# A change to a kernel

A Trainium2 kernel in raw Bass for eight cores. Each change is traced through the code before it is run; then its result is given, and at the end why.

## The inputs

The reference program's inputs, by name, type and shape, before any split over the cores:

~~~text
x: float32 [2, 1024, 256]
cond_1024: float32 [2, 256]
L0_cond_W: float32 [512, 512]
L0_cond_W_b: float32 [512]
L0_cond_U: float32 [512, 256]
L0_cond_U_b: float32 [256]
L0_attn_Wq: float32 [1024, 128]
L0_attn_Wk: float32 [256, 128]
L0_attn_Wv: float32 [256, 128]
L0_attn_Wo: float32 [256, 1024]
L0_attn_q_phase_angle: float32 [16]
L0_attn_alibi_log_slopes: float32 [16]
L0_cond2_W1: float32 [256, 256]
L0_cond2_b1: float32 [256]
L0_cond2_W2: float32 [256, 256]
L0_cond2_b2: float32 [256]
L0_ffn_Wg: float32 [8, 256]
L0_ffn_bg: float32 [8]
L0_ffn_W1: float32 [8, 64, 256]
L0_ffn_W2: float32 [8, 256, 64]
~~~

## The kernel

This version passes the check below. Parts that the changes do not touch are left out, as marked.

~~~python
from contextlib import ExitStack
import concourse.bass as bass
import numpy as np
from concourse import mybir
F32 = mybir.dt.float32
F16 = mybir.dt.float16
U32 = mybir.dt.uint32
I32 = mybir.dt.int32
ACT = mybir.ActivationFunctionType
ALU = mybir.AluOpType
AX = mybir.AxisListType
P = 128
B, T, D = 2, 1024, 256
CORES = 8
STRIPES = CORES // B
ROWS = T // STRIPES
KT = D // P
G3 = 3 * D
GT = G3 // P
WSCALE = 64.0
# ... lines 21 to 28 stand in the diff
IC = INNER // P
NB = T // P
KEY_CHUNKS = P // STEPS
QW = P // STRIPES
HALF_T = T // 2
SCORE_SCALE = HD ** -0.5
POS_SCALE = 16.0
# ... lines 36 to 42 left out
EXPERTS, RANK = 8, 64
ER = EXPERTS * RANK
MT = ER // P
QB = ROWS // P
FFN_SCALE = 2.0
# ... lines 48 to 50 left out
def build(nc, ins, out):
    with ExitStack() as ctx:
        def sb(name, shape, dt=F32):
            return ctx.enter_context(nc.sbuf_tensor(name, shape, dt))
        kept = Kept()
        kept.ident = sb("ident", [P, P])
        kept.ident16 = sb("ident16", [P, P], F16)
        kept.big_ident, kept.ident_by_key = sb("big_ident", [P, P], F16), sb("ident_by_key", [P, P], F16)
        kept.hist_hi, kept.hist_lo = (sb(name, [P, KT, NB, STEPS, KEY_CHUNKS], F16) for name in ("hist_hi", "hist_lo"))
        kept.stripe_is = sb("stripe_is", [P, STRIPES])
        kept.x_rows = sb("x_rows", [P, KT, ROWS])
        kept.wq_hi, kept.wq_lo = sb("wq_hi", [P, INNER], F16), sb("wq_lo", [P, INNER], F16)
        kept.wkv_hi, kept.wkv_lo = sb("wkv_hi", [P, 2, GROUPS * HD], F16), sb("wkv_lo", [P, 2, GROUPS * HD], F16)
        kept.woT_hi, kept.woT_lo = sb("woT_hi", [P, IC, D], F16), sb("woT_lo", [P, IC, D], F16)
        kept.w1_hi, kept.w1_lo = sb("w1_hi", [P, KT, ER], F16), sb("w1_lo", [P, KT, ER], F16)
        kept.wg_hi, kept.wg_lo = sb("wg_hi", [P, KT, EXPERTS], F16), sb("wg_lo", [P, KT, EXPERTS], F16)
        kept.w2T_hi, kept.w2T_lo = sb("w2T_hi", [P, MT, D], F16), sb("w2T_lo", [P, MT, D], F16)
        kept.bg_wide = sb("bg_wide", [P, EXPERTS])
        kept.gate = sb("gate", [P, KT])
        kept.spread = sb("spread", [64, ER], F16)
        kept.expert_no = sb("expert_no", [P, EXPERTS])
        kept.mask_q = sb("mask_q", [P, P], F16)
        kept.mask_k = sb("mask_k", [P, QW], F16)
        kept.wo_raw, kept.w1_raw, kept.w2_raw = sb("wo_raw", [P, IC, D]), sb("w1_raw", [P, KT, ER]), sb("w2_raw", [P, MT, D])
        kept.wg_raw = sb("wg_raw", [P, KT, EXPERTS])
        kept.select = sb("select", [P, STRIPES, P], F16)
        kept.q_a = sb("q_a", [P, GROUPS, NB, REP, QW], F16)
        kept.k_a = sb("k_a", [P, GROUPS, T], F16)
        kept.v_hi, kept.v_lo = sb("v_hi", [P, NB, GROUPS, 2 * HD], F16), sb("v_lo", [P, NB, GROUPS, 2 * HD], F16)
# ... lines 80 to 83 left out
def gru_phase(nc, ctx, sems, ins, kept):
    def sb(name, shape, dt=F32):
        return ctx.enter_context(nc.sbuf_tensor(name, shape, dt))
    def sem(name):
        return sems.enter_context(nc.semaphore(name))
    w_hi, w_lo = sb("w_hi", [P, 2 * KT, G3], F16), sb("w_lo", [P, 2 * KT, G3], F16)
    bias = sb("bias", [P, GT])
    scaled_bias = sb("scaled_bias", [P, GT])
# ... lines 92 to 98 stand in the diff
    t32, t_hi, t_lo = sb("t32", wide), sb("t_hi", wide, F16), sb("t_lo", wide, F16)
# ... lines 100 to 127 stand in the diff
    x_in = [sem(f"x_in{c}") for c in range(2)]
    w_in = [[sem(f"w_in{n}_{part}") for part in ("W", "U")] for n in range(2)]
    angle_in, slope_in, small_in, bias_in, h0_in, wq_in, tables_in, stripe_in, rest_in, cond_in, late_in, ident_in, keys_in = (
        sem(name) for name in ("angle_in", "slope_in", "small_in", "bias_in", "h0_in", "wq_in", "tables_in", "stripe_in", "rest_in", "cond_in", "late_in", "ident_in", "keys_in"))
    warm_set, bias_set = sem("warm_set"), sem("bias_set")
    x_hi_set, x_split = [sem(f"x_hi_set{c}") for c in range(2)], sem("x_split")
    w_hi_set, w_split = sem("w_hi_set"), sem("w_split")
    xp_sums, xp_hi_set, xp_split = sem("xp_sums"), sem("xp_hi_set"), sem("xp_split")
    angles_set, sines_set, prepared, rotated = sem("angles_set"), sem("sines_set"), sem("prepared"), sem("rotated")
    slope_exp_set, part_hi_set = sem("slope_exp_set"), sem("part_hi_set")
    layer_sums, layer_act, layer_h = sem("layer_sums"), sem("layer_act"), sem("layer_h")
    start_set = sem("start_set")
    t_hi_set, t_lo_set, uh_hi_set, uh_lo_set = sem("t_hi_set"), sem("t_lo_set"), sem("uh_hi_set"), sem("uh_lo_set")
    rh_hi_set, rh_lo_set = sem("rh_hi_set"), sem("rh_lo_set")
    r_sum, u_sum, c_sum_set = sem("r_sum"), sem("u_sum"), sem("c_sum_set")
    r_set, u_set, c_set = sem("r_set"), sem("u_set"), sem("c_set")
    rh32_set, uh32_set, t32_set, h32_set = sem("rh32_set"), sem("uh32_set"), sem("t32_set"), sem("h32_set")
# ... lines 145 to 150 stand in the diff
    HALF_STEPS, HALF_CHUNKS = STEPS // 2, CHUNKS // 2
    R, U, C = 0, 1, 2
    LAYER_AT = 3
    early = [(wkv_raw[:, n, :], kept.wkv_hi[:, n, :], kept.wkv_lo[:, n, :]) for n in range(2)]
    for n in range(2):
        half, cols = slice(HEADS // 2 * n, HEADS // 2 * (n + 1)), slice(512 * n, 512 * (n + 1))
        early += [(wq_turned[:, half, :, :].rearrange("p h d x -> p (h d x)"), kept.wq_hi[:, cols], kept.wq_lo[:, cols])]
    TURNED = 2
    late = [(kept.wg_raw[:, :, :], kept.wg_hi[:, :, :])]
    late += [(kept.w1_raw[:, k, :], kept.w1_hi[:, k, :]) for k in range(KT)]
    late += [(kept.wo_raw[:, c:c + 2, :], kept.woT_hi[:, c:c + 2, :]) for c in range(0, IC, 2)]
    late += [(kept.w2_raw[:, c:c + 2, :], kept.w2T_hi[:, c:c + 2, :]) for c in range(0, MT, 2)]
    def in_blocks(state):
        return state.rearrange("p k (b j) -> p k b j", j=KEY_CHUNKS)
    def by_head(a, n):
# ... lines 166 to 171 stand in the diff
        more = engine.value_load(unsettled[0:1, 0:1], min_val=0, max_val=P)
        with engine.If(more > 0):
            with engine.Fori(0, 2 * CHUNKS):
                again = engine.value_load(unsettled[0:1, 0:1], min_val=0, max_val=P)
                with engine.If(again > 0):
                    one_pass()
                    engine.wait_ge(verdict[name], 1)
                    engine.sem_inc(verdict[name], -1)
# ... lines 180 to 184 left out
    def _(sp):
# ... lines 186 to 221 left out
    def _(pool):
        G = nc.gpsimd
        done = 0
        def step(op):
            nonlocal done
            op.then_inc(prepared, 1)
            done += 1
            pool.wait_ge(prepared, done)
# ... lines 230 to 232 left out
        for part in TURN:
# ... lines 234 to 268 left out
        def slopes():
# ... lines 270 to 272 left out
            rest, part = slope_rest[64:67, :], slope_part[64:67, :, :]
# ... lines 274 to 281 left out
            for j in range(HEADS // 2):
                g, first = divmod(2 * j, REP)
# ... lines 284 to 291 left out
        for j, (raw, hi, lo) in enumerate(early):
            pool.wait_ge(part_hi_set, j + 1)
            step(G.tensor_tensor(lo, raw, hi, ALU.subtract))
        pool.wait_ge(layer_act, 1)
        G.tensor_tensor(c_h[:, :], c_sum[:, :], c_sig[:, :], ALU.mult).then_inc(layer_h, 1)
        pool.wait_ge(layer_act, 2)
        step(G.tensor_scalar(kept.gate[:, :], kept.gate[:, :], 1.0, None, ALU.add))
        def history():
            for q in range(STEPS):
# ... lines 301 to 307 stand in the diff
        A = nc.scalar.activation
        act.dma_start(bias[:, :], ins["gru_bias"]).then_inc(bias_in, 16)
        act.dma_start(slope[64:67, :], ins["log_slope"].broadcast_to((3, HEADS))).then_inc(slope_in, 16)
        for name, at, part_in in zip(("W", "U"), W_PARTS, w_in[0]):
            act.dma_start(w_raw[:, 0:KT, at], ins[name][0:KT * P, :].rearrange("(k p) n -> p k n", p=P)).then_inc(part_in, 16)
        act.dma_start(h0T[:, :], ins["cond"]).then_inc(h0_in, 16)
        def weights_high(n, part):
            at = W_PARTS[part]
# ... lines 316 to 355 left out
        def layer(n, to):
# ... lines 357 to 359 left out
            for m in range(KT):
                if n == 0:
                    A(c_sum[:, m:m + 1], side_bank[:, m:m + 1], ACT.Identity, bias=c_bias[:, n, m:m + 1])
                last = A(to[:, m:m + 1], side_bank[:, m:m + 1], ACT.Sigmoid, bias=c_bias[:, n, m:m + 1])
            last.then_inc(layer_act, 1)
        def keep(q):
            act.wait_ge(h32_set, q + 1)
            A(kept.hist_hi[:, :, :, q, :], in_blocks(h32[q % 2][:, :, :]), ACT.Copy).then_inc(hist_hi_set, 1)
        def from_zero(l):
            act.wait_ge(u_sum, 1)
# ... lines 370 to 376 stand in the diff
            for q in range(cold, count):
                l = first + q
                act.wait_ge(r_sum, q + 1 - cold)
                A(r_gate[:, :, :], sums(r_bank, l), ACT.Sigmoid, scale=1 / WSCALE).then_inc(r_set, 1)
                act.wait_ge(u_sum, q + 1)
                A(u_not[q % 2][:, :, :], sums(u_bank, l), ACT.Sigmoid, scale=-1 / WSCALE)
                A(u_gate[q % 3][:, :, :], sums(u_bank, l), ACT.Sigmoid, scale=1 / WSCALE).then_inc(u_set, 1)
                act.wait_ge(c_sum_set, q + 1)
# ... lines 385 to 407 stand in the diff
        V = nc.vector
        def weights_low(n, part):
            at = W_PARTS[part]
            for k in range(KT * n, KT * (n + 1)):
                dve.wait_ge(w_hi_set, 2 * KT * n + KT * part + k % KT + 1)
                V.scalar_tensor_tensor(out=w_lo[:, k, at], in0=w_raw[:, k, at], scalar=WSCALE, in1=w_hi[:, k, at],
                                       op0=ALU.mult, op1=ALU.subtract).then_inc(w_split, 1)
# ... lines 415 to 441 left out
        def warm_up():
            last = WARM - 1
# ... lines 444 to 446 left out
            for q in range(1, WARM):
                before = h32[(q - 1) % 2][:, :, :]
# ... lines 449 to 460 left out
                V.tensor_tensor(t32[:, :, :], cand, u_not[q % 2][:, :, :], ALU.mult).then_inc(t32_set, 1)
                dve.wait_ge(uh32_set, q)
                dve.wait_ge(t32_set, q)
                if q < last:
                    V.tensor_tensor(h32[q % 2][:, :, :], t32[:, :, :], uh32[:, :, :], ALU.add).then_inc(h32_set, 1)
            V.tensor_tensor(t_hi[:, :, 1:CHUNKS], t32[:, :, 0:CHUNKS - 1], uh32[:, :, 0:CHUNKS - 1], ALU.add).then_inc(t_hi_set, 1)
            V.tensor_tensor(starts[0][:, :, 1:CHUNKS], t32[:, :, 0:CHUNKS - 1], uh32[:, :, 0:CHUNKS - 1], ALU.add).then_inc(start_set, 1)
            dve.sem_inc(c_set, -WARM)
# ... lines 469 to 475 stand in the diff
                if q:
                    dve.wait_ge(h32_set, q)
                dve.wait_ge(r_set, q + 1)
                V.tensor_tensor(rh_hi[:, :, :], r_gate[:, :, :], before, ALU.mult).then_inc(rh_hi_set, 1)
                if precise:
                    V.tensor_tensor(rh32[:, :, :], r_gate[:, :, :], before, ALU.mult).then_inc(rh32_set, 1)
                    dve.wait_ge(rh32_set, q + 1)
                    V.tensor_tensor(rh_lo[:, :, :], rh32[:, :, :], rh_hi[:, :, :], ALU.subtract).then_inc(rh_lo_set, 1)
                dve.wait_ge(u_set, q + 1)
                if q < last:
                    V.tensor_tensor(uh_hi[:, :, :], u_gate[q % 3][:, :, :], before, ALU.mult).then_inc(uh_hi_set, 1)
                V.tensor_tensor(uh32[:, :, :], u_gate[q % 3][:, :, :], before, ALU.mult).then_inc(uh32_set, 1)
                if precise and q < last:
                    dve.wait_ge(uh32_set, q + 1)
                    V.tensor_tensor(uh_lo[:, :, :], uh32[:, :, :], uh_hi[:, :, :], ALU.subtract).then_inc(uh_lo_set, 1)
                dve.wait_ge(c_set, q + 1)
                not_u = u_not[q % 2][:, :, :]
                if q < last:
                    V.tensor_tensor(t_hi[:, :, :], cand, not_u, ALU.mult).then_inc(t_hi_set, 1)
                V.tensor_tensor(t32[:, :, :], cand, not_u, ALU.mult).then_inc(t32_set, 1)
                dve.wait_ge(uh32_set, q + 1)
                dve.wait_ge(t32_set, q + 1)
                if precise and q < last:
# ... lines 499 to 504 stand in the diff
                        dve.wait_ge(decay_set, q - 1)
                    V.tensor_tensor(decay[:, :, :], decay[:, :, :] if q > 1 else u_gate[0][:, :, :], u_gate[q % 3][:, :, :], ALU.mult).then_inc(decay_set, 1)
            dve.wait_ge(h32_set, STEPS)
        def take_off(precise):
            for counted_up in (r_set, u_set, c_set, h32_set, uh32_set, t32_set):
                dve.sem_inc(counted_up, -STEPS)
            if precise:
# ... lines 512 to 518 stand in the diff
            dve.wait_ge(moved, moves + 1)
# ... lines 520 to 545 stand in the diff
            dve.wait_ge(verdict["dve"], 1)
            for name in ("pe", "act", "pool"):
                dve.sem_inc(verdict[name], 1)
# ... lines 549 to 554 stand in the diff
            dve.wait_ge(compared, 1)
            V.tensor_copy(t_hi[:, :, :], starts[-1][:, :, :]).then_inc(compared, 1)
            dve.wait_ge(compared, 2)
            dve.sem_inc(compared, -2)
            V.tensor_tensor(t_lo[:, :, :], starts[-1][:, :, :], t_hi[:, :, :], ALU.subtract).then_inc(t_lo_set, 1)
# ... lines 560 to 570 stand in the diff
        MM = nc.tensor.matmul
        def keep_warm(count):
            for _ in range(count):
                MM(banks[0][0:HD, 0:GROUPS * HD], kept.v_hi[:, 0, 0, HD:2 * HD], kept.v_hi[:, 0, :, HD:2 * HD], start=True, stop=True)
        pe.wait_ge(warm_set, 1)
        pe.wait_ge(x_in[0], 16)
        keep_warm(36)
# ... lines 578 to 591 left out
        pe.wait_ge(w_split, 4 * KT)
        pe.wait_ge(ident_in, 32)
        pe.wait_ge(xp_split, len(units))
        def input_parts(quad, inputs):
            for g, bank in enumerate((r_bank, u_bank, c_bank)):
                for m in range(KT):
# ... lines 598 to 610 stand in the diff
            for n in range(count):
                MM(dst[:, n % KT, :], w_hi[:, KT, g * D:g * D + P], zeros[:, :], start=False, stop=True, skip_group_check=True)
        def take(work, count):
            for _, _mm in zip(range(count), work):
                pass
# ... lines 616 to 628 stand in the diff
                    ahead = input_parts(l // QUAD + 1, inputs) if l + QUAD < STEPS else iter(())
                if q > cold:
                    pe.wait_ge(uh_hi_set, q - cold)
                    products(r_bank, l, R, uh_hi, both)
                    products(u_bank, l, U, uh_hi, both)
                    if precise:
                        pe.wait_ge(uh_lo_set, q)
# ... lines 636 to 658 left out
                take(ahead, share - share // 2)
                take(beside, 1)
            pe.sem_inc(t_hi_set, cold - count)
            pe.sem_inc(rh_hi_set, cold - count)
            pe.sem_inc(uh_hi_set, 1 + cold - count)
            if precise:
# ... lines 665 to 670 stand in the diff
            for n, (w, rhs) in enumerate(((c1T, h0T), (c2T, c_h))):
                if n == 0:
                    pe.wait_ge(cond_in, COND)
                    pe.wait_ge(h0_in, 16)
                else:
                    yield
# ... lines 677 to 684 left out
        def check():
            pe.wait_ge(counted, 1)
            pe.sem_inc(counted, -1)
            MM(side_bank[0:1, 0:1], apart[:, :], ones[:, :], start=True, stop=True).then_inc(verdict["dve"], 1)
        def last_pass():
            one_pass(True)
            check()
# ... lines 692 to 699 stand in the diff
        until_settled(pe, "pe", last_pass)
def attention_phase(nc, ctx, sems, out, kept):
    def sb(name, shape, dt=F32):
        return ctx.enter_context(nc.sbuf_tensor(name, shape, dt))
    def sem(name):
        return sems.enter_context(nc.semaphore(f"att_{name}"))
    ident, ident16, big_ident, ident_by_key = kept.ident, kept.ident16, kept.big_ident, kept.ident_by_key
    q_a, k_a, v_hi, v_lo = kept.q_a, kept.k_a, kept.v_hi, kept.v_lo
    q_b, k_b = sb("q_b", [P, GROUPS, NB, REP, QW], F16), sb("k_b", [P, GROUPS, T], F16)
    hist_hi, hist_lo = kept.hist_hi, kept.hist_lo
# ... lines 710 to 718 left out
    share = [sb(f"share{i}", [P, 2, P]) for i in range(2)]
# ... lines 720 to 726 left out
    first, second, either, lead, weight = (sb(name, [P, QB, EXPERTS]) for name in ("first", "second", "either", "lead", "weight"))
# ... lines 728 to 733 left out
    banks = [ctx.enter_context(nc.psum_tensor(f"att_bank{i}", [P, 512], F32)) for i in range(8)]
# ... lines 735 to 754 left out
    HALF_NB = NB // 2
# ... lines 756 to 762 left out
    SIDE_BANK = [4, 5, 6, 7, 5, 6, 7, 6, 7, 6, 7, 4]
# ... lines 764 to 773 left out
    beside = [[] for _ in tiles]
    before_tiles = [("max", i) for i in range(HALF_NB)] + [("row", 0)]
    for n, count in enumerate((3, 3, 2, 0, 1, 1, 2, 1, 1, 1, 1, 1, 1, 2) + (1,) * PER_GROUP * (GROUPS - 2)):
        done = HALF_NB + sum(op == "max" for ops in beside for op, _ in ops)
# ... lines 778 to 784 left out
    def max_width(i):
        _, qb, c = maxima[i]
        return min(HALF_T, P * (qb + 1 - HALF_NB * c))
    def first_block(t):
        _, half, kb = tiles[t]
# ... lines 790 to 799 left out
    def _(sp):
# ... lines 801 to 805 left out
    def _(pool):
        G = nc.gpsimd
# ... lines 808 to 832 left out
        for _ in late:
            pass
    @block.scalar
    def _(act):
        A = nc.scalar.activation
        A(table_out[:, :], ident[:, 0:1], ACT.Exp)
        def side_high(j):
            kind, n, c = sides[j]
            bank = banks[SIDE_BANK[j]]
            act.wait_ge(side_sums, j + 1)
            if kind == "v":
                A(v_hi[:, 2 * n:2 * n + 2, :, 0:HD], bank[:, :].rearrange("p (a g d) -> p a g d", a=2, g=GROUPS), ACT.Copy,
                  scale=1 / WSCALE).then_inc(side_hi, 1)
            else:
                for e in range(2):
# ... lines 848 to 850 left out
                    else:
                        A(q_a[0:HD, n, :, e:REP:2, :], rows.rearrange("p (b a i) -> p b a i", a=2, b=NB), ACT.Copy,
                          scale=1 / WSCALE).then_inc(side_hi, 1)
# ... lines 854 to 912 left out
    def _(dve):
        V = nc.vector
# ... lines 915 to 918 left out
        def side_low(j):
            kind, n, c = sides[j]
            bank = banks[SIDE_BANK[j]]
            at = slice(HALF_T * c, HALF_T * (c + 1))
            for e in range(PARTS[kind]):
                dve.wait_ge(side_hi, parts_before[j] + e + 1)
                if kind == "v":
                    to, of, high = v_lo[:, 2 * n:2 * n + 2, :, 0:HD], bank[:, :].rearrange("p (a g d) -> p a g d", a=2, g=GROUPS), v_hi[:, 2 * n:2 * n + 2, :, 0:HD]
                elif kind == "k":
                    to, of, high = k_b[0:HD, 2 * n + e, at], bank[HD * e:HD * (e + 1), :], k_a[0:HD, 2 * n + e, at]
                else:
                    to, of, high = (q_b[HD:P, n, :, e:REP:2, :],
# ... lines 931 to 950 left out
        def take(ops):
            for op, i in ops:
                if op == "max":
                    maximum(i)
                    if i + 1 in max_before:
                        peaks(max_before.index(i + 1) - 1)
        def normalize(g, half, steps=range(4)):
# ... lines 958 to 1006 left out
        V.scalar_tensor_tensor(out=logits[:, :, :], in0=l_bank[:, 0:QB * EXPERTS].rearrange("p (q e) -> p q e", q=QB), scalar=1 / WSCALE,
                               in1=kept.bg_wide[:, :].rearrange("p (a e) -> p a e", a=1).broadcast_to((P, QB, EXPERTS)),
                               op0=ALU.mult, op1=ALU.add).then_inc(router, 1)
        dve.wait_ge(router, 1)
        for q in range(QB):
            last = V.max(top[:, q, :], logits[:, q, :])
# ... lines 1013 to 1015 left out
        for q in range(QB):
            last = V.max_index(top_no[:, q, :], top[:, q, :], logits[:, q, :])
# ... lines 1018 to 1021 left out
        for q in range(QB):
            for n, to in enumerate((first, second)):
                last = V.tensor_scalar(to[:, q, :], kept.expert_no[:, :], top_no32[:, q, n:n + 1], FFN_SCALE / 2, ALU.is_equal, ALU.mult)
# ... lines 1025 to 1030 left out
        for to, done in ((weight_split16[:, :, 0:EXPERTS], weight_hi_set), (weight, weight_hi_set)):
# ... lines 1032 to 1052 left out
        MM, turn = nc.tensor.matmul, nc.tensor.transpose
# ... lines 1054 to 1159 left out
        def take(ops):
            for op, i in ops:
                (maximum if op == "max" else row)(i)
        def keep_warm(count, bank=s_bank[1]):
# ... lines 1164 to 1233 left out
    key_rows = np.zeros((P - HD, T), np.float16)
    key_rows[0:3] = POS_SCALE * np.arange(T)
    key_rows[32] = PEAK_SCALE
# ... lines 1237 to 1265 left out
    for core in range(CORES):
# ... lines 1267 to 1271 left out
    for core in range(CORES):
# ... lines 1273 to 1275 left out
~~~

## The check

Each version is built for the chip and then run in the instruction-level simulator with its race detector on. The run must end, and the outputs must be finite and agree with the reference within bounds. A version can fail by a data race, a semaphore race, a deadlock, NaN or inf, wrong values, a read of memory that it has not written, or a refusal by the build. The simulator fills memory that was never written with NaN and refuses most reads of bytes that still belong to an earlier tile.

## Change 1, to the kernel above

~~~diff
--- before.py
+++ after.py
@@ -21,8 +21,10 @@
 STEPS = 16
 CHUNKS = T // STEPS
 QUAD = 4
-WARM = 4
+WARM = 8
 AGREE = 2.0 ** -18
+SMALL = 2.0 ** -7
+UP = 1024.0
 HEADS, GROUPS, HD = 16, 4, 64
 REP = HEADS // GROUPS
 INNER = HEADS * HD
@@ -92,7 +94,7 @@
     h0T = sb("h0T", [P, KT])
     xp_hi, xp_lo = sb("xp_hi", [P, GT, STEPS, CHUNKS], F16), sb("xp_lo", [P, GT, STEPS, CHUNKS], F16)
     wide = [P, KT, CHUNKS]
-    starts = [sb(f"start{i}", wide) for i in range(4)]
+    starts = [sb(f"start{i}", wide) for i in range(3)]
     h32 = [sb(f"h32_{i}", wide) for i in range(2)]
     rh32, rh_hi, rh_lo = sb("rh32", wide), sb("rh_hi", wide, F16), sb("rh_lo", wide, F16)
     uh32, uh_hi, uh_lo = sb("uh32", wide), sb("uh_hi", wide, F16), sb("uh_lo", wide, F16)
@@ -100,28 +102,44 @@
     r_gate = sb("r_gate", wide)
     u_gate, u_not = [sb(f"u_gate{i}", wide) for i in range(3)], [sb(f"u_not{i}", wide) for i in range(2)]
     zeros = sb("zeros", [P, CHUNKS], F16)
+    path = sb("path", [P, KT, STEPS + 1, CHUNKS], F16)
+    off = sb("off", wide, F16)
+    off_r, off_rh, off_u, off_z, off_c = (sb(name, wide, F16) for name in ("off_r", "off_rh", "off_u", "off_z", "off_c"))
+    gap, ahead_of = sb("gap", wide), sb("ahead_of", wide)
+    off_sq = sb("off_sq", wide)
     decay, miss, move = sb("decay", wide), sb("miss", wide), sb("move", wide)
-    miss_sq = sb("miss_sq", [P, KT, CHUNKS - 1])
+    miss_sq = sb("miss_sq", [P, 2, KT, CHUNKS])
     worst = sb("worst", [P, 1])
     apart = sb("apart", [P, 1])
     ones = sb("ones", [P, 1])
     unsettled = sb("unsettled", [1, 1], I32)
     table_out = sb("table_out", [P, 1])
-    angle, whole_turns = sb("angle", [P, HEADS]), sb("whole_turns", [P, HEADS])
-    sin, half_sin, cos = sb("sin", [P, HEADS]), sb("half_sin", [P, HEADS]), sb("cos", [P, HEADS])
-    slope, slope_rest = sb("slope", [P, HEADS]), sb("slope_rest", [P, HEADS])
-    slope_part = sb("slope_part", [P, 3, HEADS], F16)
-    wq_raw = sb("wq_raw", [P, HEADS, HD // 2, 2])
-    wq_turned = sb("wq_turned", [P, HEADS, HD // 2, 2])
-    even, odd = sb("even", [P, HEADS // 2, HD // 2]), sb("odd", [P, HEADS // 2, HD // 2])
-    key_rows, ident_in_time, mask_q_in_time = sb("key_rows", [P, T], F16), sb("ident_in_time", [P, P], F16), sb("mask_q_in_time", [P, P], F16)
-    wkv_raw = sb("wkv_raw", [P, 2, GROUPS * HD])
-    c_bias = sb("c_bias", [P, 2, KT])
-    c_sum, c_sig, c_h = sb("c_sum", [P, KT]), sb("c_sig", [P, KT]), sb("c_h", [P, KT])
-    xT = sb("xT", [P, KT, T])
-    xT_hi, xT_lo = sb("xT_hi", [P, KT, STEPS, CHUNKS], F16), sb("xT_lo", [P, KT, STEPS, CHUNKS], F16)
-    w_raw = sb("w_raw", [P, 2 * KT, G3])
-    c1T, c2T = sb("c1T", [P, KT, D]), sb("c2T", [P, KT, D])
+    beginning = ExitStack()
+    def early_sb(name, shape, dt=F32):
+        return beginning.enter_context(nc.sbuf_tensor(name, shape, dt))
+    angle, whole_turns = early_sb("angle", [P, HEADS]), early_sb("whole_turns", [P, HEADS])
+    sin, half_sin, cos = early_sb("sin", [P, HEADS]), early_sb("half_sin", [P, HEADS]), early_sb("cos", [P, HEADS])
+    slope, slope_rest = early_sb("slope", [P, HEADS]), early_sb("slope_rest", [P, HEADS])
+    slope_part = early_sb("slope_part", [P, 3, HEADS], F16)
+    wq_raw = early_sb("wq_raw", [P, HEADS, HD // 2, 2])
+    wq_turned = early_sb("wq_turned", [P, HEADS, HD // 2, 2])
+    even, odd = early_sb("even", [P, HEADS // 2, HD // 2]), early_sb("odd", [P, HEADS // 2, HD // 2])
+    key_rows, ident_in_time, mask_q_in_time = early_sb("key_rows", [P, T], F16), early_sb("ident_in_time", [P, P], F16), early_sb("mask_q_in_time", [P, P], F16)
+    wkv_raw = early_sb("wkv_raw", [P, 2, GROUPS * HD])
+    c_bias = early_sb("c_bias", [P, 2, KT])
+    c_sum, c_sig, c_h = early_sb("c_sum", [P, KT]), early_sb("c_sig", [P, KT]), early_sb("c_h", [P, KT])
+    xT = early_sb("xT", [P, KT, T])
+    xT_hi, xT_lo = early_sb("xT_hi", [P, KT, STEPS, CHUNKS], F16), early_sb("xT_lo", [P, KT, STEPS, CHUNKS], F16)
+    w_raw = early_sb("w_raw", [P, 2 * KT, G3])
+    c1T, c2T = early_sb("c1T", [P, KT, D]), early_sb("c2T", [P, KT, D])
+    beginning.close()
+    steps_wide, four = [P, KT, STEPS, CHUNKS], [P, KT, QUAD, CHUNKS]
+    r_at, u_at, c_at = sb("r_at", steps_wide), sb("u_at", steps_wide), sb("c_at", steps_wide)
+    u_not_at, c_sq_at, rh_hi_at = sb("u_not_at", steps_wide, F16), sb("c_sq_at", steps_wide, F16), sb("rh_hi_at", steps_wide, F16)
+    by_r, by_u, by_c = sb("by_r", steps_wide, F16), sb("by_u", steps_wide, F16), sb("by_c", steps_wide, F16)
+    rest_up = sb("rest_up", [P, KT, STEPS + 1, CHUNKS], F16)
+    rh_at, rh_lo_at = [sb(f"rh_at{i}", four) for i in range(2)], [sb(f"rh_lo_at{i}", four, F16) for i in range(2)]
+    less_c, more_c, u_less, rest = sb("less_c", four), sb("more_c", four), sb("u_less", four), [sb(f"rest{i}", four) for i in range(2)]
     banks = [ctx.enter_context(nc.psum_tensor(f"gru_bank{i}", [P, 512], F32)) for i in range(8)]
     r_bank, u_bank, c_bank, cand_bank, side_bank = banks[0:2], banks[2:4], banks[4:6], banks[6], banks[7]
     cand = cand_bank[:, 0:KT * CHUNKS].rearrange("p (k j) -> p k j", k=KT)
@@ -145,6 +163,15 @@
     decay_set = sem("decay_set")
     hist_hi_set, hist_lo_set = sem("hist_hi_set"), sem("hist_lo_set")
     moved, compared, counted = sem("moved"), sem("compared"), sem("counted")
+    path_set, ends_set = sem("path_set"), sem("ends_set")
+    r4_sum, u4_sum, c4_sum, r4_set, u4_set, c4_set, c_sq_set = (sem(name) for name in (
+        "r4_sum", "u4_sum", "c4_sum", "r4_set", "u4_set", "c4_set", "c_sq_set"))
+    rh4_set, rh4_hi_set, rh4_lo_set, less_set, more_set, u_less_set, rest_set, rest_up_set, by_set = (sem(name) for name in (
+        "rh4_set", "rh4_hi_set", "rh4_lo_set", "less_set", "more_set", "u_less_set", "rest_set", "rest_up_set", "by_set"))
+    off_start_set, off_sum, off_r_sum, off_u_sum, off_c_sum = (sem(name) for name in (
+        "off_start_set", "off_sum", "off_r_sum", "off_u_sum", "off_c_sum"))
+    off_set, off_r_set, off_rh_set, off_u_set, off_z_set, off_c_set, off_kept, off_seen = (sem(name) for name in (
+        "off_set", "off_r_set", "off_rh_set", "off_u_set", "off_z_set", "off_c_set", "off_kept", "off_seen"))
     verdict = {name: sem(f"verdict_{name}") for name in ("pe", "act", "dve", "pool")}
     W_PARTS = (slice(0, 2 * D), slice(2 * D, G3))
     units = [(c, m) for c in range(2) for m in range(GT)]
@@ -166,6 +193,14 @@
         return a.rearrange("p (h a) -> p h a", a=1).broadcast_to((a.shape[0], a.shape[1], n))
     def sums(bank, l):
         return bank[(l // QUAD) % 2][:, :].rearrange("p (m q j) -> p m q j", m=KT, q=QUAD)[:, :, l % QUAD, :]
+    off_bank = [cand_bank, side_bank]
+    def off_at(n):
+        return off_bank[n % 2][:, :].rearrange("p (s k j) -> p s k j", s=4, k=KT)[:, n // 2 % 4, :, :]
+    def quad(a, n):
+        return a[:, :, QUAD * n:QUAD * (n + 1), :]
+    def four_sums(bank, n):
+        return bank[n % 2][:, :].rearrange("p (k q j) -> p k q j", k=KT, q=QUAD)
+    QUADS = STEPS // QUAD
     def until_settled(engine, name, one_pass):
         engine.wait_ge(verdict[name], 1)
         engine.sem_inc(verdict[name], -1)
@@ -301,7 +336,24 @@
                 pool.wait_ge(hist_hi_set, q + 1)
                 G.tensor_tensor(kept.hist_lo[:, :, :, q, :], in_blocks(h32[q % 2][:, :, :]), kept.hist_hi[:, :, :, q, :], ALU.subtract).then_inc(hist_lo_set, 1)
             pool.sem_inc(hist_hi_set, -STEPS)
-        history()
+        def history_from_path():
+            pool.wait_ge(path_set, 1 + STEPS)
+            pool.wait_ge(off_r_set, 1)
+            step(G.memset(miss_sq[:, :, :, :], 0.0))
+            for q in range(STEPS):
+                last = G.tensor_copy(kept.hist_hi[:, :, :, q, :], in_blocks(path[:, :, q + 1, :]))
+            step(last)
+        def sizes():
+            pool.wait_ge(off_start_set, 2)
+            step(G.tensor_scalar(off_sq[:, :, :], rest_up[:, :, 0, :], 1 / UP, None, ALU.mult))
+            step(G.tensor_tensor(miss_sq[:, 1, :, :], off_sq[:, :, :], off_sq[:, :, :], ALU.mult))
+            for q in range(STEPS - 1):
+                pool.wait_ge(off_kept, q + 1)
+                step(G.tensor_tensor(in_blocks(off_sq[:, :, :]), kept.hist_lo[:, :, :, q, :], kept.hist_lo[:, :, :, q, :], ALU.mult))
+                step(G.tensor_tensor(miss_sq[:, 1, :, :], miss_sq[:, 1, :, :], off_sq[:, :, :], ALU.add))
+            pool.sem_inc(off_seen, 1)
+        history_from_path()
+        sizes()
         until_settled(pool, "pool", history)
     @block.scalar
     def _(act):
@@ -370,7 +422,37 @@
             A(u_not[0][:, :, :], sums(u_bank, l), ACT.Sigmoid, scale=-1 / WSCALE)
             act.wait_ge(c_sum_set, 1)
             A(cand, sums(c_bank, l), ACT.Tanh, scale=1 / WSCALE).then_inc(c_set, 1)
-        def one_pass(first=0, beside=None, layers=None, kept_too=False):
+        def keep_path(q):
+            act.wait_ge(h32_set, q + 1)
+            A(path[:, :, q + 1, :], h32[q % 2][:, :, :], ACT.Copy).then_inc(path_set, 1)
+        def evaluate():
+            for n in range(QUADS + 2):
+                if n < QUADS:
+                    act.wait_ge(r4_sum, n + 1)
+                    A(quad(r_at, n), four_sums(r_bank, n), ACT.Sigmoid, scale=1 / WSCALE).then_inc(r4_set, 1)
+                    act.wait_ge(u4_sum, n + 1)
+                    A(quad(u_not_at, n), four_sums(u_bank, n), ACT.Sigmoid, scale=-1 / WSCALE)
+                    A(quad(u_at, n), four_sums(u_bank, n), ACT.Sigmoid, scale=1 / WSCALE).then_inc(u4_set, 1)
+                    act.wait_ge(rh4_set, n + 1)
+                    A(quad(rh_hi_at, n), rh_at[n % 2][:, :, :, :], ACT.Copy).then_inc(rh4_hi_set, 1)
+                if 1 <= n <= QUADS:
+                    act.wait_ge(c4_sum, n)
+                    A(quad(c_at, n - 1), four_sums(c_bank, n - 1), ACT.Tanh, scale=1 / WSCALE).then_inc(c4_set, 1)
+                    act.wait_ge(c4_set, n)
+                    A(quad(c_sq_at, n - 1), quad(c_at, n - 1), ACT.Square).then_inc(c_sq_set, 1)
+                if n >= 2:
+                    act.wait_ge(rest_set, n - 1)
+                    first = QUAD * (n - 2) + 1
+                    A(rest_up[:, :, first:first + QUAD, :], rest[n % 2][:, :, :, :], ACT.Copy, scale=UP).then_inc(rest_up_set, 1)
+        def linear_pass(number):
+            before = (STEPS + 1) * number
+            for l in range(STEPS + 1):
+                act.wait_ge(off_sum, before + l + 1)
+                if l < STEPS:
+                    A(off[:, :, :], off_at(l), ACT.Copy).then_inc(off_set, 1)
+                if number and l:
+                    A(kept.hist_lo[:, :, :, l - 1, :], in_blocks(off_at(l)), ACT.Copy, scale=1 / UP).then_inc(off_kept, 1)
+        def one_pass(first=0, beside=None, layers=None, kept_too=False, path_too=False):
             count, cold = STEPS - first, int(first > 0)
             if cold:
                 from_zero(first)
@@ -385,23 +467,28 @@
                 A(cand, sums(c_bank, l), ACT.Tanh, scale=1 / WSCALE).then_inc(c_set, 1)
                 if kept_too and q:
                     keep(q - 1)
+                if path_too and q:
+                    keep_path(q - 1)
                 if beside is not None:
                     next(beside, None)
                 if layers and q in layers:
                     layer(*layers[q])
             if kept_too:
                 keep(count - 1)
+            if path_too:
+                keep_path(count - 1)
             act.sem_inc(r_sum, cold - count)
             for counted_up in (u_sum, c_sum_set):
                 act.sem_inc(counted_up, -count)
         work = preparation()
         one_pass(STEPS - WARM, work)
         one_pass(0, work)
-        one_pass(0, work, {LAYER_AT + 5: (0, c_sig), LAYER_AT + 10: (1, kept.gate)})
-        one_pass(0, work)
+        one_pass(0, work, {LAYER_AT + 5: (0, c_sig), LAYER_AT + 10: (1, kept.gate)}, path_too=True)
+        evaluate()
         for _ in work:
             pass
-        one_pass(kept_too=True)
+        for number in range(2):
+            linear_pass(number)
         until_settled(act, "act", lambda: one_pass(kept_too=True))
     @block.vector
     def _(dve):
@@ -469,7 +556,83 @@
             for counted_up in (r_set, u_set, uh32_set, t32_set, h32_set):
                 dve.sem_inc(counted_up, 1 - WARM)
             dve.wait_ge(start_set, 2)
-        def steps(start, precise, with_decay=True, kept_too=False):
+        def evaluate():
+            for n in range(QUADS + 1):
+                if n < QUADS:
+                    dve.wait_ge(r4_set, n + 1)
+                    V.tensor_tensor(rh_at[n % 2][:, :, :, :], quad(r_at, n), quad(path, n), ALU.mult).then_inc(rh4_set, 1)
+                if n:
+                    m, after = n - 1, path[:, :, QUAD * (n - 1) + 1:QUAD * n + 1, :]
+                    dve.wait_ge(c4_set, n)
+                    if m:
+                        dve.wait_ge(by_set, 3 * m)
+                    V.tensor_tensor(less_c[:, :, :, :], quad(path, m), quad(c_at, m), ALU.subtract).then_inc(less_set, 1)
+                    V.tensor_tensor(more_c[:, :, :, :], quad(c_at, m), after, ALU.subtract).then_inc(more_set, 1)
+                if n < QUADS:
+                    dve.wait_ge(rh4_hi_set, n + 1)
+                    V.tensor_tensor(rh_lo_at[n % 2][:, :, :, :], rh_at[n % 2][:, :, :, :], quad(rh_hi_at, n), ALU.subtract).then_inc(rh4_lo_set, 1)
+                if n:
+                    dve.wait_ge(less_set, n)
+                    V.tensor_tensor(u_less[:, :, :, :], quad(u_at, m), less_c[:, :, :, :], ALU.mult).then_inc(u_less_set, 1)
+                    dve.wait_ge(c_sq_set, n)
+                    V.scalar_tensor_tensor(out=quad(by_c, m), in0=quad(c_sq_at, m), scalar=1.0, in1=quad(u_not_at, m), op0=ALU.subtract, op1=ALU.mult).then_inc(by_set, 1)
+                    dve.wait_ge(more_set, n)
+                    dve.wait_ge(u_less_set, n)
+                    if m >= 2:
+                        dve.wait_ge(rest_up_set, m - 1)
+                    V.tensor_tensor(rest[m % 2][:, :, :, :], u_less[:, :, :, :], more_c[:, :, :, :], ALU.add).then_inc(rest_set, 1)
+                    V.scalar_tensor_tensor(out=quad(by_u, m), in0=quad(u_at, m), scalar=1.0, in1=u_less[:, :, :, :], op0=ALU.subtract, op1=ALU.mult).then_inc(by_set, 1)
+                if n < QUADS:
+                    dve.wait_ge(rh4_set, n + 1)
+                    V.scalar_tensor_tensor(out=quad(by_r, n), in0=quad(r_at, n), scalar=1.0, in1=rh_at[n % 2][:, :, :, :], op0=ALU.subtract, op1=ALU.mult).then_inc(by_set, 1)
+        def linear_pass(number):
+            done = STEPS * number
+            for l in range(STEPS):
+                dve.wait_ge(off_r_sum, done + l + 1)
+                V.scalar_tensor_tensor(out=off_rh[:, :, :], in0=sums(r_bank, l), scalar=-1 / WSCALE, in1=by_r[:, :, l, :], op0=ALU.mult, op1=ALU.mult).then_inc(off_rh_set, 1)
+                dve.wait_ge(off_set, done + l + 1)
+                V.tensor_tensor(off_r[:, :, :], off[:, :, :], r_at[:, :, l, :], ALU.mult).then_inc(off_r_set, 1)
+                V.tensor_tensor(off_u[:, :, :], off[:, :, :], u_at[:, :, l, :], ALU.mult).then_inc(off_u_set, 1)
+                dve.wait_ge(off_u_sum, done + l + 1)
+                V.scalar_tensor_tensor(out=off_z[:, :, :], in0=sums(u_bank, l), scalar=-1 / WSCALE, in1=by_u[:, :, l, :], op0=ALU.mult, op1=ALU.mult).then_inc(off_z_set, 1)
+                dve.wait_ge(off_c_sum, done + l + 1)
+                V.scalar_tensor_tensor(out=off_c[:, :, :], in0=sums(c_bank, l), scalar=-1 / WSCALE, in1=by_c[:, :, l, :], op0=ALU.mult, op1=ALU.mult).then_inc(off_c_set, 1)
+            dve.wait_ge(off_sum, (STEPS + 1) * (number + 1))
+        def off_start(now):
+            V.tensor_tensor(t32[:, :, :], now[:, :, :], path[:, :, 0, :], ALU.subtract).then_inc(moved, 1)
+            dve.wait_ge(path_set, 1 + STEPS)
+            V.tensor_tensor(gap[:, :, 0:CHUNKS - 1], path[:, :, STEPS, 0:CHUNKS - 1], path[:, :, 0, 1:CHUNKS], ALU.subtract).then_inc(moved, 1)
+            dve.wait_ge(moved, moves + 1)
+            V.tensor_scalar(rest_up[:, :, 0, :], t32[:, :, :], UP, None, ALU.mult).then_inc(off_start_set, 1)
+        def aim(number):
+            dve.wait_ge(off_start_set, number + 1)
+            V.scalar_tensor_tensor(out=ahead_of[:, :, 0:CHUNKS - 1], in0=gap[:, :, 0:CHUNKS - 1], scalar=-UP, in1=rest_up[:, :, 0, 1:CHUNKS],
+                                   op0=ALU.mult, op1=ALU.add).then_inc(moved, 1)
+        def correct_off():
+            nonlocal moves
+            V.tensor_tensor(miss[:, :, 0:CHUNKS - 1], off_at(STEPS)[:, :, 0:CHUNKS - 1], ahead_of[:, :, 0:CHUNKS - 1], ALU.subtract).then_inc(moved, 1)
+            dve.wait_ge(moved, moves + 1)
+            for k in range(KT):
+                V.tensor_tensor_scan(move[:, k, 1:CHUNKS], decay[:, k, 0:CHUNKS - 1], miss[:, k, 0:CHUNKS - 1], 0.0, ALU.mult, ALU.add).then_inc(moved, 1)
+            moves += 1 + KT
+            dve.wait_ge(moved, moves)
+            V.tensor_tensor(rest_up[:, :, 0, :], rest_up[:, :, 0, :], move[:, :, :], ALU.add).then_inc(off_start_set, 1)
+        def compare_off():
+            ratio = (SMALL / (AGREE * UP)) ** 2
+            dve.wait_ge(off_kept, STEPS)
+            V.tensor_tensor(miss[:, :, 0:CHUNKS - 1], off_at(STEPS)[:, :, 0:CHUNKS - 1], ahead_of[:, :, 0:CHUNKS - 1], ALU.subtract).then_inc(compared, 1)
+            dve.wait_ge(compared, 1)
+            dve.wait_ge(off_seen, 1)
+            V.scalar_tensor_tensor(out=miss_sq[:, 0, :, 0:CHUNKS - 1], in0=miss[:, :, 0:CHUNKS - 1], scalar=ratio, in1=miss[:, :, 0:CHUNKS - 1],
+                                   op0=ALU.mult, op1=ALU.mult).then_inc(compared, 1)
+            dve.wait_ge(compared, 2)
+            V.tensor_reduce(worst[:, :], miss_sq[:, :, :, :].rearrange("p a k j -> p (a k j)"), AX.X, ALU.max).then_inc(compared, 1)
+            dve.wait_ge(compared, 3)
+            V.tensor_scalar(apart[:, :], worst[:, :], SMALL ** 2, None, ALU.is_gt).then_inc(counted, 1)
+            dve.sem_inc(compared, -3)
+            V.scalar_tensor_tensor(out=ends[:, :, :], in0=off_at(STEPS), scalar=1 / UP, in1=path[:, :, STEPS, :], op0=ALU.mult, op1=ALU.add).then_inc(ends_set, 1)
+            dve.wait_ge(ends_set, 1)
+        def steps(start, precise, with_decay=True, kept_too=False, path_too=False):
             last = STEPS - 1
             for q in range(STEPS):
                 before = h32[(q - 1) % 2][:, :, :] if q else start[:, :, :]
@@ -499,6 +662,8 @@
                     V.tensor_tensor(t_lo[:, :, :], t32[:, :, :], t_hi[:, :, :], ALU.subtract).then_inc(t_lo_set, 1)
                 if kept_too and q >= 2:
                     dve.wait_ge(hist_lo_set, q - 1)
+                if path_too and q >= 2:
+                    dve.wait_ge(path_set, q)
                 V.tensor_tensor(h32[q % 2][:, :, :], t32[:, :, :], uh32[:, :, :], ALU.add).then_inc(h32_set, 1)
                 if with_decay and q:
                     if q > 1:
@@ -512,7 +677,7 @@
                 dve.sem_inc(rh32_set, -STEPS)
         ends = h32[(STEPS - 1) % 2]
         moves = 0
-        def correct(was, now, precise):
+        def correct(was, now, last):
             nonlocal moves
             V.tensor_tensor(miss[:, :, 0:CHUNKS - 1], ends[:, :, 0:CHUNKS - 1], was[:, :, 1:CHUNKS], ALU.subtract).then_inc(moved, 1)
             dve.wait_ge(decay_set, STEPS - 1)
@@ -520,26 +685,24 @@
             for k in range(KT):
                 V.tensor_tensor_scan(move[:, k, 1:CHUNKS], decay[:, k, 0:CHUNKS - 1], miss[:, k, 0:CHUNKS - 1], 0.0, ALU.mult, ALU.add).then_inc(moved, 1)
             dve.wait_ge(moved, moves + 1 + KT)
-            V.tensor_tensor(t_hi[:, :, :], was[:, :, :], move[:, :, :], ALU.add).then_inc(t_hi_set, 1)
+            if not last:
+                V.tensor_tensor(t_hi[:, :, :], was[:, :, :], move[:, :, :], ALU.add).then_inc(t_hi_set, 1)
             V.tensor_tensor(now[:, :, :], was[:, :, :], move[:, :, :], ALU.add).then_inc(moved, 1)
             moves += 2 + KT
             dve.wait_ge(moved, moves)
-            if precise:
-                V.tensor_tensor(t_lo[:, :, :], now[:, :, :], t_hi[:, :, :], ALU.subtract).then_inc(t_lo_set, 1)
+            if not last:
+                V.tensor_tensor(path[:, :, 0, :], was[:, :, :], move[:, :, :], ALU.add).then_inc(path_set, 1)
             dve.sem_inc(decay_set, 1 - STEPS)
         def compare():
             V.tensor_tensor(miss[:, :, 0:CHUNKS - 1], ends[:, :, 0:CHUNKS - 1], starts[-1][:, :, 1:CHUNKS], ALU.subtract).then_inc(compared, 1)
             dve.wait_ge(compared, 1)
-            V.tensor_tensor(miss_sq[:, :, :], miss[:, :, 0:CHUNKS - 1], miss[:, :, 0:CHUNKS - 1], ALU.mult).then_inc(compared, 1)
+            V.tensor_tensor(miss_sq[:, 0, :, 0:CHUNKS - 1], miss[:, :, 0:CHUNKS - 1], miss[:, :, 0:CHUNKS - 1], ALU.mult).then_inc(compared, 1)
             dve.wait_ge(compared, 2)
-            V.tensor_reduce(worst[:, :], miss_sq[:, :, :].rearrange("p k j -> p (k j)"), AX.X, ALU.max).then_inc(compared, 1)
+            V.tensor_reduce(worst[:, :], miss_sq[:, 0, :, :].rearrange("p k j -> p (k j)"), AX.X, ALU.max).then_inc(compared, 1)
             dve.wait_ge(compared, 3)
             V.tensor_scalar(apart[:, :], worst[:, :], AGREE ** 2, None, ALU.is_gt).then_inc(counted, 1)
             dve.sem_inc(compared, -3)
         def conclude():
-            dve.wait_ge(hist_lo_set, STEPS)
-            dve.sem_inc(hist_lo_set, -STEPS)
-            take_off(True)
             dve.wait_ge(verdict["dve"], 1)
             dve.sem_inc(verdict["dve"], -1)
             V.tensor_copy(unsettled[:, :], side_bank[0:1, 0:1]).then_inc(verdict["dve"], 1)
@@ -549,6 +712,9 @@
         def last_pass():
             steps(starts[-1], True, with_decay=False, kept_too=True)
             compare()
+            dve.wait_ge(hist_lo_set, STEPS)
+            dve.sem_inc(hist_lo_set, -STEPS)
+            take_off(True)
             conclude()
         def again():
             V.tensor_copy(starts[-1][:, :, 1:CHUNKS], ends[:, :, 0:CHUNKS - 1]).then_inc(compared, 1)
@@ -560,11 +726,27 @@
             dve.sem_inc(t_hi_set, 1)
             last_pass()
         warm_up()
-        for i, (precise, next_precise) in enumerate(((False, False), (False, True), (True, True))):
-            steps(starts[i], precise)
-            take_off(precise)
-            correct(starts[i], starts[i + 1], next_precise)
-        last_pass()
+        for i in range(2):
+            steps(starts[i], False, path_too=(i == 1))
+            if i == 0:
+                take_off(False)
+            correct(starts[i], starts[i + 1], i == 1)
+        off_start(starts[-1])
+        take_off(False)
+        evaluate()
+        moves += 2
+        aim(0)
+        moves += 1
+        dve.wait_ge(by_set, 3 * QUADS)
+        linear_pass(0)
+        dve.wait_ge(moved, moves)
+        correct_off()
+        aim(1)
+        moves += 1
+        linear_pass(1)
+        dve.wait_ge(moved, moves)
+        compare_off()
+        conclude()
         until_settled(dve, "dve", again)
     @block.tensor
     def _(pe):
@@ -598,13 +780,13 @@
                     for i, xp in enumerate(inputs):
                         yield MM(bank[quad % 2][:, 256 * m:256 * (m + 1)], kept.ident16[:, :], xp[:, KT * g + m, QUAD * quad:QUAD * (quad + 1), :],
                                  start=(m == 0 and i == 0), stop=True, skip_group_check=True)
-        def products(bank, l, g, of, weights):
+        def products(bank, l, g, of, weights, fresh=False):
             dst = sums(bank, l)
             for k in range(KT):
                 for w in weights:
                     for m in range(KT):
                         mm = MM(dst[:, m, :], w[:, KT + k, g * D + m * P:g * D + (m + 1) * P], of[:, k, :],
-                                start=False, stop=True, skip_group_check=True)
+                                start=(fresh and m == k == 0), stop=True, skip_group_check=True)
             return mm
         def add_zeros(bank, l, g, count):
             dst = sums(bank, l)
@@ -616,13 +798,13 @@
         def one_pass(precise, inputs=(xp_hi, xp_lo), first=0, beside=iter(())):
             both = (w_hi, w_lo) if precise else (w_hi,)
             count, cold = STEPS - first, int(first > 0)
-            share = -(-KT * GT // 2 * len(inputs) // QUAD)
+            share = -(-KT * GT // 2 * len(inputs) // (QUAD - (first + cold) % QUAD))
             for n, mm in enumerate(input_parts(first // QUAD, inputs)):
                 if cold and n == 2 * KT * len(inputs) - 1:
                     mm.then_inc(u_sum, 1)
             if cold:
                 mm.then_inc(c_sum_set, 1)
-            ahead = iter(())
+            ahead = input_parts(first // QUAD + 1, inputs) if cold else iter(())
             for q in range(cold, count):
                 l = first + q
                 if l % QUAD == 0:
@@ -665,6 +847,84 @@
                 for counted_up in (t_lo_set, rh_lo_set):
                     pe.sem_inc(counted_up, -count)
                 pe.sem_inc(uh_lo_set, 1 - count)
+        def four_inputs(bank, n, g):
+            for m in range(KT):
+                for i, xp in enumerate((xp_hi, xp_lo)):
+                    MM(four_sums(bank, n)[:, m, :, :], kept.ident16[:, :], xp[:, KT * g + m, QUAD * n:QUAD * (n + 1), :],
+                       start=(m == 0 and i == 0), stop=True, skip_group_check=True)
+        def four_products(bank, n, g, of, weights):
+            for w in weights:
+                for k in range(KT):
+                    for m in range(KT):
+                        mm = MM(four_sums(bank, n)[:, m, :, :], w[:, KT + k, g * D + m * P:g * D + (m + 1) * P], of[:, k, :, :],
+                                start=False, stop=True, skip_group_check=True)
+            return mm
+        def evaluate():
+            pe.wait_ge(path_set, 1 + STEPS)
+            for n in range(QUADS + 1):
+                if n < QUADS:
+                    if n >= 2:
+                        pe.wait_ge(r4_set, n - 1)
+                        pe.wait_ge(u4_set, n - 1)
+                    four_inputs(r_bank, n, R)
+                    four_products(r_bank, n, R, quad(path, n), (w_hi, w_lo)).then_inc(r4_sum, 1)
+                    four_inputs(u_bank, n, U)
+                    four_products(u_bank, n, U, quad(path, n), (w_hi, w_lo)).then_inc(u4_sum, 1)
+                if n:
+                    if n >= 3:
+                        pe.wait_ge(c4_set, n - 2)
+                    four_inputs(c_bank, n - 1, C)
+                    pe.wait_ge(rh4_hi_set, n)
+                    four_products(c_bank, n - 1, C, quad(rh_hi_at, n - 1), (w_hi, w_lo))
+                    pe.wait_ge(rh4_lo_set, n)
+                    four_products(c_bank, n - 1, C, rh_lo_at[(n - 1) % 2][:, :, :, :], (w_hi,)).then_inc(c4_sum, 1)
+        def rest_products(n):
+            skip = int(n == 0)
+            for k in range(KT):
+                for m in range(KT):
+                    yield MM(four_sums(r_bank, n)[:, m, skip:, :], w_hi[:, KT + k, R * D + m * P:R * D + (m + 1) * P],
+                             rest_up[:, k, QUAD * n + skip:QUAD * (n + 1), :], start=(m == k == 0), stop=True, skip_group_check=True)
+        def add_off(n, part):
+            return MM(off_at(n), kept.ident16[:, :], part, start=False, stop=True, skip_group_check=True)
+        def linear_pass(number):
+            done = STEPS * number
+            pe.wait_ge(rest_up_set, 1)
+            for _ in rest_products(0):
+                pass
+            pe.wait_ge(off_start_set, number + 1)
+            start = rest_up[:, :, 0, :]
+            MM(off_at(0), kept.ident16[:, :], start, start=True, stop=True, skip_group_check=True).then_inc(off_sum, 1)
+            products(r_bank, 0, R, start, (w_hi,)).then_inc(off_r_sum, 1)
+            for l in range(STEPS):
+                fresh = l % QUAD == 0
+                if fresh and l + QUAD < STEPS:
+                    pe.wait_ge(rest_up_set, l // QUAD + 2)
+                    ahead = rest_products(l // QUAD + 1)
+                if l:
+                    pe.wait_ge(off_c_set, done + l)
+                    add_off(l, off_c[:, :, :]).then_inc(off_sum, 1)
+                    products(r_bank, l, R, off_c, (w_hi,)).then_inc(off_r_sum, 1)
+                take(ahead, 1)
+                pe.wait_ge(off_rh_set, done + l + 1)
+                products(c_bank, l, C, off_rh, (w_hi,), fresh)
+                pe.wait_ge(off_set, done + l + 1)
+                products(u_bank, l, U, off, (w_hi,), fresh).then_inc(off_u_sum, 1)
+                pe.wait_ge(off_r_set, done + l + 1)
+                products(c_bank, l, C, off_r, (w_hi,)).then_inc(off_c_sum, 1)
+                n = l + 1
+                if number and l:
+                    pe.wait_ge(off_kept, l)
+                MM(off_at(n), kept.ident16[:, :], rest_up[:, :, n, :], start=(n // 2 % 4 == 0), stop=True, skip_group_check=True)
+                pe.wait_ge(off_u_set, done + l + 1)
+                add_off(n, off_u[:, :, :])
+                if n < STEPS:
+                    products(r_bank, n, R, off_u, (w_hi,))
+                pe.wait_ge(off_z_set, done + l + 1)
+                add_off(n, off_z[:, :, :])
+                if n < STEPS:
+                    products(r_bank, n, R, off_z, (w_hi,))
+            pe.wait_ge(off_c_set, done + STEPS)
+            add_off(STEPS, off_c[:, :, :]).then_inc(off_sum, 1)
         def layers():
             for _ in range(LAYER_AT):
                 yield
@@ -692,8 +952,9 @@
         one_pass(False, (xp_hi,), STEPS - WARM)
         one_pass(False, (xp_hi,))
         one_pass(False, beside=layers())
-        one_pass(True)
-        one_pass(True)
+        evaluate()
+        linear_pass(0)
+        linear_pass(1)
         keep_warm(8)
         check()
         keep_warm(8)
~~~

### Trace

1. The diff in order.
 - Constants: `WARM` 4→8, new `SMALL`, `UP`.
 - SBUF: `starts` has 3 tiles; new `path`, `off*`, `gap`, `ahead_of`, `off_sq`; `miss_sq` is wider; the early tiles move to `beginning`, closed before `r_at` … `rest`.
 - 31 semaphores; views `off_at` (banks 6, 7), `four_sums`, `quad`.
 - Pool: `history_from_path`, `sizes`.
 - ACT: `keep_path`, `evaluate`, `linear_pass`.
 - DVE: the same two, plus `off_start`, `aim`, `correct_off`, `compare_off`; `correct` and `conclude` change.
 - PE: `share` and `ahead` for the warm pass, `fresh`, `evaluate`, `linear_pass`.

2. Space. The kept tiles printed come to 85808 bytes per partition (8192 each for `q_a`, `k_a`, `v_hi`, `v_lo`, `wo_raw`, for example). The GRU tiles before `beginning` are w 12288, biases and `h0T` 96 padded, xp 24576, the wide tiles with `t*` and gates 8704, `zeros` 128, `path` 4352, `off*` 1536, `gap`/`ahead_of`/`off_sq` 1536, decay/miss/move 1536, `miss_sq` 1024, small ones 160. Running total: 141744. The late set is 3·8192 + 6·4096 + 4352 + 16384 = 69888. Sum 211632, against about 208 KiB, which the Trainium skill gives as usable. It fits by about 1200 bytes; lines 80 to 83 are left out.

3. Does the reuse of early bytes race? Early tiles total about 48 KiB, so `r_at`, `u_at`, `c_at` and the first half-width tiles lie over them; `rest_up`, at 49152, lies beyond. Pool's early subtractions are all `step`s, then `c_h` increments `layer_h`, on which PE's second layer depends, and ACT's `layer(1)` at q=13 follows. `w_raw` reads end before `w_split` reaches 4·KT, which PE awaits. ACT writes `r_at` after `r4_sum`, which follows `path_set` 17, so after these. ACT drains `work` after `evaluate`; the printed `late` entries read only kept raw tiles. ACT's `preparation` is left out, but the early parts must precede layer 1, since Pool awaits `part_hi_set` 4 before `c_h`.

4. Warm pass, first=8, cold=1. `share` = ceil(6/(4−1)) = 2. At l=9, 10, 11 six matmuls of quad 3 are taken, the whole of `input_parts(3)` with one input, into bank index 1, while quad 2 uses index 0. Counts come off as `cold - count`, `-WARM`, `1 - WARM`, all derived from the constant. Full passes keep a share of ceil(6/4) or 3, as before.

5. `path`. `correct` at i=0 writes slot 0 and makes `path_set` 1; ACT's `keep_path(q)` adds 16. DVE before writing h32 at q=2 waits for 2: slot 0 plus the copy of step 0, which last used h32[0]. At q=15 it waits for 15: the copy of step 13, also h32[1]. DVE's own increment precedes every h32 that ACT awaits, so no other order of increments can meet the wait. Is h32_set lowered under a waiting ACT? `off_start` waits `path_set` 17 before `take_off`; closed.
 PE runs two full passes, DVE two `steps`; t_hi is given by warm-up and by `correct` at i=0 only. Matches.

6. `evaluate`. PE n=0 fills r, u; ACT gives r4_set 1, u4_set 1; DVE gives rh4_set 1; ACT rh4_hi_set 1; DVE rh_lo. At n=1 PE does the next r, u and then c of 0; ACT reads r, u, awaits rh4_set 2, which DVE sets before awaiting c4_set 1. No cycle. At n=2 PE reuses bank 0 after r4_set 1 and u4_set 1; at n=3 c bank 0 after c4_set 1.
 `by_set` at DVE n=2 must be 3: by_r0, by_c0, by_u0, exactly the readers of `u_less`. `rest[0]` is reused at m=2 after rest_up_set 1. `rh_lo_at[0]` is rewritten at n=2 after c4_set 2, past PE's read. The final n=4 gives 4+8=12 = 3·QUADS. ACT's n=5 writes rest_up slots 13 to 16.

7. `linear_pass`, signals. off_sum: 1 at l=0, 15 in the loop, 1 at the end = 17, as `(STEPS + 1) * number` has it. off_r_sum, off_u_sum, off_c_sum: 16 each. At l=0 PE awaits off_rh, off, off_r, and DVE produces off_rh, off_r, off_u, then awaits off_u_sum, off_c_sum; PE then awaits off_u, off_z. No loop of waits. For l=15, `n < STEPS` is false and no r product is made.

8. Its PSUM use. `off_at(l+1)` is in the other bank from `off_at(l)`, which ACT may be reading. It shares a bank with `off_at(l-1)`, whose copy was closed by off_set at the previous step, and in pass 1 by off_kept ≥ l. Clears fall at n=0, 8, 16 in bank 6 and n=1, 9 in bank 7. Can a clear spoil an open sum? At n=8 `off_at(6)` is complete; per the Trainium skill's PSUM page the first flag clears bits and not data, and later columns then overwrite. `r_bank`: `rest_products` clears the next quad's bank, spread one per step over four steps, before l=3's product into l=4. DVE's reads are closed by off_rh_set, off_z_set, off_c_set before PE rewrites the same bank.
 `compare_off` reads bank 6 after off_kept 16, so not beside ACT; `check` writes bank 7 only, after `counted`.

9. SBUF reuse: `off` is rewritten after off_sum l+2, which needs off_c, issued after DVE's last read of `off`. `off_u`, `off_z` are rewritten after off_r_sum l+2, past PE's reads. `rest_up` slot 0 is rewritten after off_sum 17; Pool reads it at off_start_set 2 and nothing rewrites it. `gap` is read after off_start_set, which a later DVE instruction raises. `moved` counts: 2 in `off_start`, 1 per `aim`, 1+KT in `correct_off`, agreeing with `moves`.

10. Pool: `miss_sq` is zeroed before use; DVE awaits off_seen 1 before writing half 0, so column 63 is 0. The 15 trips await off_kept up to 15. Every Pool operand is SBUF. DVE's `scalar_tensor_tensor` calls take one PSUM input each.

11. Arithmetic. `by_r` = (r−1)·r·h with scale −1/W gives δr·h; `by_u` and `by_c` match u(1−u)(h−c) and (1−c²)(1−u). `rest` is u(h−c)+c−h', the residual. hist_hi takes path slot q+1 and hist_lo takes off_at(q+1)/UP: the same step. Ratio = (2^-7/(2^-18·2^10))² = 4, so the limit equals miss > 2^-18. A larger miss or offset leads to `again`, from `ends`, whose moved `take_off` and hist_lo wait now sit in `last_pass`, while the first `conclude` needs neither.

12. Weighing. No fault is found in counts, banks or lifetimes. The riskiest new accesses are the writes of `r_at` over early tiles, closed by `pe.wait_ge(path_set, 1 + STEPS)` together with the layer chain, and the tight SBUF total. The residue is the left-out preparation lines and the numerical quality of two linear passes, guarded by the fallback. The forecast is a pass.

Verdict before the run: it passes the check (chance of passing: 77 in 100).

### Result

The version passed the check. It also gave the right result on a Trainium2 chip.

## Why change 1 passed

A near version failed with a data race:

~~~text
PsumBankConflict: PSUM bank conflict (core 0): DVE READ(gru_bank6) and the earlier Activation READ(gru_bank6) both use PSUM bank 6, partitions 0-31, and nothing orders them: the earlier instruction is Activation instruction #266 and engine DVE is only synchronized with Activation instructions through #263.
Prior Instruction I-870 : ACT Activation wait:S[off_sum]>=1 out=[dt.float16@off_set:[[128, 128], [1, 128]]] in=[dt.float32@gru_bank6_set:[[512, 128], [1, 128]], 0, 1, 0] func=ActivationFunctionType.Copy  update:S[off_set]++1
[cut]
~~~

From that version to this one (the hunks that bear on the fault; one other is left out):

~~~diff
--- before.py
+++ after.py
@@ -589,14 +589,13 @@
             done = STEPS * number
             for l in range(STEPS):
-                d = off_at(l)
-                dve.wait_ge(off_sum, (STEPS + 1) * number + l + 1)
-                V.scalar_tensor_tensor(out=off_r[:, :, :], in0=d, scalar=-1.0, in1=r_at[:, :, l, :], op0=ALU.mult, op1=ALU.mult).then_inc(off_r_set, 1)
                 dve.wait_ge(off_r_sum, done + l + 1)
-                V.scalar_tensor_tensor(out=off_rh[:, :, :], in0=sums(r_bank, l), scalar=1 / WSCALE, in1=by_r[:, :, l, :], op0=ALU.mult, op1=ALU.mult).then_inc(off_rh_set, 1)
-                V.tensor_tensor(off_u[:, :, :], d, u_at[:, :, l, :], ALU.mult).then_inc(off_u_set, 1)
+                V.scalar_tensor_tensor(out=off_rh[:, :, :], in0=sums(r_bank, l), scalar=-1 / WSCALE, in1=by_r[:, :, l, :], op0=ALU.mult, op1=ALU.mult).then_inc(off_rh_set, 1)
+                dve.wait_ge(off_set, done + l + 1)
+                V.tensor_tensor(off_r[:, :, :], off[:, :, :], r_at[:, :, l, :], ALU.mult).then_inc(off_r_set, 1)
+                V.tensor_tensor(off_u[:, :, :], off[:, :, :], u_at[:, :, l, :], ALU.mult).then_inc(off_u_set, 1)
                 dve.wait_ge(off_u_sum, done + l + 1)
                 V.scalar_tensor_tensor(out=off_z[:, :, :], in0=sums(u_bank, l), scalar=-1 / WSCALE, in1=by_u[:, :, l, :], op0=ALU.mult, op1=ALU.mult).then_inc(off_z_set, 1)
                 dve.wait_ge(off_c_sum, done + l + 1)
-                V.scalar_tensor_tensor(out=off_c[:, :, :], in0=sums(c_bank, l), scalar=1 / WSCALE, in1=by_c[:, :, l, :], op0=ALU.mult, op1=ALU.mult).then_inc(off_c_set, 1)
+                V.scalar_tensor_tensor(out=off_c[:, :, :], in0=sums(c_bank, l), scalar=-1 / WSCALE, in1=by_c[:, :, l, :], op0=ALU.mult, op1=ALU.mult).then_inc(off_c_set, 1)
             dve.wait_ge(off_sum, (STEPS + 1) * (number + 1))
         def off_start(now):
@@ -621,4 +620,5 @@
         def compare_off():
             ratio = (SMALL / (AGREE * UP)) ** 2
+            dve.wait_ge(off_kept, STEPS)
             V.tensor_tensor(miss[:, :, 0:CHUNKS - 1], off_at(STEPS)[:, :, 0:CHUNKS - 1], ahead_of[:, :, 0:CHUNKS - 1], ALU.subtract).then_inc(compared, 1)
             dve.wait_ge(compared, 1)
~~~

The easiest place to break is the pair of banks behind `off_at`. ACT copies `off_at(l)` out of bank 6 or 7, and DVE needs the same value at the same step. In the near version both waited only on `off_sum` and DVE read `d = off_at(l)` from PSUM, so nothing ordered the two reads. The message shows this for bank 6: the ACT copy is I-870, which waits `off_sum` >= 1, so it is the first step of the first pass. The DVE reader is not named; likely it is the `off_r` instruction, the first to read `d`.

The deciding rule is in the message and in the Trainium skill's PSUM page: two engines may not use one bank and quadrant at once, two reads included.

Here DVE does `dve.wait_ge(off_set, done + l + 1)` and reads the SBUF tile `off`, so in the loop only ACT reads those banks. The sign moves from `off_r` to the -1 / WSCALE factors of `off_rh` and `off_c`.

At the end of pass 1 DVE does read `off_at(STEPS)`, in bank 6, where ACT makes its sixteenth `hist_lo` copy. `dve.wait_ge(off_kept, STEPS)` orders that pair; no run shown lacks this line alone.

The trace in hindsight. The forecast was right. Step 8 settled only the pair at the end of pass 1, with `compare_off` reads bank 6 after off_kept 16; steps 8 and 9 hold that ACT reads the bank and DVE reads `off`, but never ask whether DVE and ACT could read one bank together in the loop.
Step 2, "85808": the printed kept shapes sum to 85784 bytes, or 85824 with each padded to 32. With the padded sum, the later figures 141744 and 211632 become 141760 and 211648.
Step 6, "exactly the readers of `u_less`": only the `rest` addition and `by_u` read it; `by_r0` and `by_c0` do not.
Step 7, "no r product is made": this holds only for the products behind `n < STEPS`; at l=15 the product of `off_c` into `r_bank` is still made and raises `off_r_sum`.
Step 10, "take one PSUM input each": those in `evaluate`, `aim` and the `miss_sq` write take none.
Steps 2 and 3 rested on left-out lines. The pass settles the space and early-tile doubts for the simulator; the chip run gave the right result too.

To carry over. When a change makes DVE and ACT both consume one matmul result, check that their reads of that PSUM bank and quadrant are ordered, or that one reads an SBUF copy behind the copy's semaphore.
